# A change to a kernel

A Trainium2 kernel in raw Bass. Each change is traced through the code before it is run; then its result is given, and at the end why.

## The inputs

From the reference program:

~~~python
kernel_name = 'mk_adj_preln_d1_adj_r2_369c6d'
~~~

The reference program's inputs, by name, type and shape:

~~~text
x: float32 [64, 128, 128]
adj: float32 [64, 128, 128]
L0_gnn_w_se: float32 [3, 128]
L0_gnn_b_se: float32 [3]
L0_gnn_conv1_w: float32 [128, 128, 1]
L0_gnn_bn1_g: float32 [128]
L0_gnn_bn1_b: float32 [128]
L0_gnn_bn1_m: float32 [128]
L0_gnn_bn1_v: float32 [128]
L0_gnn_conv2_w: float32 [128, 128, 17]
L0_gnn_bn2_g: float32 [128]
L0_gnn_bn2_b: float32 [128]
L0_gnn_bn2_m: float32 [128]
L0_gnn_bn2_v: float32 [128]
L0_gnn_w_msg: float32 [128, 128]
L0_gnn_b_msg: float32 [128]
L0_gnn_w_ih: float32 [384, 256]
L0_gnn_b_ih: float32 [384]
L0_gnn_w_hh: float32 [384, 128]
L0_gnn_b_hh: float32 [384]
~~~

## The kernel

This version passes the check below. Parts that the changes do not touch are left out, as marked.

~~~python
from contextlib import ExitStack
import concourse.bass as bass
from concourse import mybir
F32 = mybir.dt.float32
F32R = mybir.dt.float32r
ALU = mybir.AluOpType
ACT = mybir.ActivationFunctionType
P = 128
NB = 64
GB = 8
CB = 4
NCH = GB // CB
NG = NB // GB
CW = CB * P
GW = GB * P
TAPS = 17
EPS = 1e-5
CPAD, UPAD, VPAD = P + 8, P // 2 + 4, P // 4 + 4
HALF, QUART = P // 2, P // 4
ORDER = "bac"
LEN1 = {"a": (TAPS + 1) // 2, "b": (TAPS + 1) // 2, "c": TAPS // 2}
def sub_taps():
    at, out = 0, []
    for u in ORDER:
        for v in ORDER:
            n = LEN1[u] // 2 if v == "c" else (LEN1[u] + 1) // 2
            out.append((at, n))
            at += n
    return out, at
SUBS, NT = sub_taps()
CONV1, MSG = NT, NT + 1
def IH(gate, part):
    return NT + 2 + 2 * gate + part
def HH(gate):
    return NT + 8 + gate
SE = NT + 11
NBLK = NT + 12
R, Z, N = 0, 1, 2
Z_BANK = (6, 2)
S_ROWS = (0, 32, 64)
SK = 67
(G1, G2, B1, B2, M1, M2, V1, V2, BIR, BIZ, BIN, BHR, BHZ, BHN,
 SC1, SC2, C1B, C2B, HR, HZ, HN, T1) = range(22)
def gnn_kernel(nc, x, adj, w_se, b_se, conv1_w, bn1_g, bn1_b, bn1_m, bn1_v, conv2_w, bn2_g, bn2_b,
               bn2_m, bn2_v, w_msg, b_msg, w_ih, b_ih, w_hh, b_hh, out):
    ctx = ExitStack()
    with ctx:
        def sb(name, shape, dt=F32):
            return ctx.enter_context(nc.sbuf_tensor(name, shape, dt))
        def sem(name):
            return ctx.enter_context(nc.semaphore(name))
        ident = sb("ident", [P, P])
        par = sb("par", [P, 24])
        se_b = sb("se_b", [SK, 1])
# ... lines 55 to 82 left out
        left = sb("left", [SK, GB, P])
        right = sb("right", [SK, GB, P])
# ... lines 85 to 91 left out
        def cut(width, which):
            a = spans[which]
            spans[which] += width
            assert spans[which] <= 9216
            return scratch[:, a:a + width]
# ... lines 97 to 99 left out
        w1_raw, msg_raw, se_raw = cut(P, 0), cut(P, 0), cut(P, 0)
# ... lines 101 to 108 left out
        gr = [cut(CW, 1) for _ in range(NCH)]
        gz = [cut(CW, 1) for _ in range(NCH)]
        gw = [cut(CW, 1) for _ in range(NCH)]
        bank = [ctx.enter_context(nc.psum_tensor(f"bank{i}", [P, CW], F32)) for i in range(8)]
        w1_landed, w_landed, se_landed, c2_landed = (
            sem("w1_landed"), sem("w_landed"), sem("se_landed"), sem("c2_landed"))
        bn_landed, gb_landed, bm_landed = sem("bn_landed"), sem("gb_landed"), sem("bm_landed")
        x_landed = [sem(f"x_landed{c}") for c in range(NCH)]
        xres_landed = [sem(f"xres_landed{c}") for c in range(NCH)]
        mask_landed = sem("mask_landed")
        out_stored = [sem(f"out_stored{c}") for c in range(NCH)]
        pool_set, pool_par, ident_ready = sem("pool_set"), sem("pool_par"), sem("ident_ready")
        pads_set, bias_set, w1_scaled, f1_ac, f1_b, fs_b, fs_ac = (
            sem("pads_set"), sem("bias_set"), sem("w1_scaled"), sem("f1_ac"), sem("f1_b"), sem("fs_b"),
            sem("fs_ac"))
        wt_ps, wt_hi_ready, wt_lo_ready = sem("wt_ps"), sem("wt_hi_ready"), sem("wt_lo_ready")
# ... lines 125 to 128 left out
        conv1_ps, c_ready, u_ready, t_ready, v_hi_ready, v_lob_ready, v_loac_ready = (
            sem("conv1_ps"), sem("c_ready"), sem("u_ready"), sem("t_ready"), sem("v_hi_ready"),
            sem("v_lob_ready"), sem("v_loac_ready"))
        conv2_ps, mbs_ready, m_ready, p_ready, y_ready, xc_hi_ready, xc_lo_ready = (
            sem("conv2_ps"), sem("mbs_ready"), sem("m_ready"), sem("p_ready"), sem("y_ready"),
            sem("xc_hi_ready"), sem("xc_lo_ready"))
        s_ps, s_ready, sq_ready, dist_ps, e_ready, a_ready = (
            sem("s_ps"), sem("s_ready"), sem("sq_ready"), sem("dist_ps"),
            sem("e_ready"), sem("a_ready"))
        at_ps, at_ready, msg_ps, msg_sum_ready, msg_ready = (
            sem("at_ps"), sem("at_ready"), sem("msg_ps"), sem("msg_sum_ready"), sem("msg_ready"))
        nmp_ps, n_hi_ready, n_lo_ready = sem("nmp_ps"), sem("n_hi_ready"), sem("n_lo_ready")
        ghn_ps, r_ps, gin_ps, z_ps, ghn_ready, r_ready, z_ready = (
            sem("ghn_ps"), sem("r_ps"), sem("gin_ps"), sem("z_ps"), sem("ghn_ready"), sem("r_ready"),
# ... lines 143 to 149 left out
        def tap1(u, k):
            return f1["a" if u == "b" and k >= LEN1["c"] else u][:, k, :]
        def tap2(u, v, k):
            if v == "b" and 2 * k + 1 < LEN1[u]:
                return fs[u][:, k, :]
            return tap1(u, 2 * k + (v == "c"))
# ... lines 156 to 160 left out
        lots = [list(range(i, min(i + CB, NBLK))) for i in range(NT, NBLK, CB)]
        plain = len(lots)
        assert plain == 3 and lots[0][0] == CONV1
        lots[0], lots[1] = lots[1], lots[0]
        lots += [list(range(i, min(i + CB, NT))) for i in range(0, NT, CB)]
        assert len(lots) == plain + 10
        LOT_BANK = (2, 3, 4) + (7, 3, 0, 1) * 3
        def vec(a):
            return a.rearrange("(p a) -> p a", a=1)
        def v_src(q):
            u, v = ORDER[q // 3], ORDER[q % 3]
            if v != "b":
                return vt[:, 2 * (q // 3) + (v == "c"), :, :]
            return u_view(u, -1, 1 + QUART, 1)
        def u_view(u, first, count, phase):
            if u == "b":
                a = 2 * (2 * first + phase) + 1 + 4
                return cp[:, :, a:a + 4 * (count - 1) + 1:4]
            a = 2 * first + phase + 2
            return (ua if u == "a" else uc)[:, :, a:a + 2 * (count - 1) + 1:2]
        block = ctx.enter_context(nc.Block())
        @block.sync
        def _(sp):
            def load_x(g, c):
                sp.dma_start(xin[:, c], x_v[NCH * g + c]).then_inc(x_landed[c], 16)
            def load_mask(g):
                sp.dma_start(mask, adj_v[g]).then_inc(mask_landed, 16)
            for c in range(NCH):
                load_x(0, c)
            sp.dma_start(w1_raw, conv1_w.rearrange("o c k -> o (c k)")).then_inc(w1_landed, 16)
            sp.dma_start(ih_raw, w_ih.rearrange("(g p) (k c) -> p g k c", g=3, k=2)).then_inc(w_landed, 16)
            sp.dma_start(w2, conv2_w).then_inc(c2_landed, 16)
            sp.dma_start(hh_raw, w_hh.rearrange("(g p) c -> p g c", g=3)).then_inc(w_landed, 16)
            sp.dma_start(msg_raw, w_msg).then_inc(w_landed, 16)
            sp.wait_ge(pool_set, 2)
            for r in S_ROWS:
                sp.dma_start(se_raw[r:r + 3, :], w_se).then_inc(se_landed, 16)
            for r in S_ROWS:
                sp.dma_start(se_b[r:r + 3, :], vec(b_se)).then_inc(se_landed, 16)
            sp.dma_start(bm[:], b_msg.partition_broadcast(P)).then_inc(bm_landed, 16)
            sp.wait_ge(hn_ready, NCH)
            for c in range(NCH):
                load_x(1, c)
            sp.wait_ge(f1_ac, 2)
            load_mask(0)
            def body(g, ahead, ahead2):
                for c in range(NCH):
                    previous(sp, out_ready, NCH * g)
                    sp.dma_start(xres[:, c], x_v[NCH * g + c]).then_inc(xres_landed[c], 16)
                if ahead:
                    sp.wait_ge(a_ready, NCH * g + NCH)
                    load_mask(g + 1)
                if ahead2:
                    sp.wait_ge(hn_ready, NCH * g + 2 * NCH)
                    for c in range(NCH):
                        load_x(g + 2, c)
                for c in range(NCH):
                    sp.wait_ge(out_ready, NCH * g + c + 1)
                    sp.dma_start(out_v[NCH * g + c], outb[:, c]).then_inc(out_stored[c], 16)
            body(0, True, True)
            with sp.Fori(1, NG - 2) as g:
                body(g, True, True)
            body(NG - 2, True, False)
            body(NG - 1, False, False)
            for c in range(NCH):
                sp.wait_ge(out_stored[c], 16 * NG)
        @block.gpsimd
        def _(pool):
            pool.memset(se_raw, 0.0).then_inc(pool_set, 1)
            pool.memset(se_b[:], 0.0).then_inc(pool_set, 1)
            pool.memset(ident[:], 0.0).then_inc(pool_set, 1)
            pool.memset(neg_half[:], -0.5).then_inc(pool_set, 1)
            pool.memset(right[:], 0.0).then_inc(pool_set, 1)
            pool.wait_ge(pool_set, 5)
            pool.affine_select(out=ident[:], in_=ident[:], compare_op=ALU.not_equal, fill=1.0, base=0,
                               pattern=[[-1, P]], channel_multiplier=1).then_inc(ident_ready, 1)
            pool.wait_ge(ident_ready, 1)
            pool.memset(right[64:67], -0.5).then_inc(pool_set, 1)
            def ln_scale(n):
                pool.wait_ge(vpe_ready, n)
                pool.tensor_tensor(rstd[:], vpe[:], neg_half[:], ALU.pow).then_inc(rstd_ready, 1)
            def cols(i):
                return par[:, i:i + 2]
            pool.wait_ge(pool_set, 6)
            pool.wait_ge(bn_landed, 8 * 16)
            pool.tensor_scalar(cols(V1), cols(V1), EPS, None, ALU.add).then_inc(pool_par, 1)
            pool.wait_ge(pool_par, 1)
            pool.tensor_tensor(cols(SC1), cols(V1), neg_half[:, 0:2], ALU.pow).then_inc(pool_par, 1)
            pool.wait_ge(pool_par, 2)
            pool.tensor_tensor(cols(SC1), cols(SC1), cols(G1), ALU.mult).then_inc(pool_par, 1)
            ln_scale(1)
            pool.wait_ge(pool_par, 3)
            pool.tensor_tensor(cols(C1B), cols(M1), cols(SC1), ALU.mult).then_inc(pool_par, 1)
            pool.wait_ge(pool_par, 4)
            pool.tensor_tensor(cols(C1B), cols(B1), cols(C1B), ALU.subtract).then_inc(pool_par, 1)
            pool.wait_ge(f1_ac, 2)
            for u in "ac":
                h = LEN1[u] // 2
                pool.tensor_tensor(fs[u], f1[u][:, 0:2 * h:2, :], f1[u][:, 1:2 * h:2, :],
                                   ALU.add).then_inc(fs_ac, 1)
            def level1(g):
                pool.wait_ge(c_ready, NCH * g + NCH)
                previous(pool, t_ready, 6 * g)
                previous(pool, v_hi_ready, 9 * g)
                n = UPAD - 1
                pool.tensor_tensor(ua[:, :, 0:n], cp[:, :, 0:2 * n:2], cp[:, :, 1:2 * n:2],
                                   ALU.subtract).then_inc(u_ready, 1)
                pool.tensor_tensor(uc[:, :, 0:n], cp[:, :, 2:2 * n + 2:2], cp[:, :, 1:2 * n:2],
                                   ALU.subtract).then_inc(u_ready, 1)
            def v_low(g, q):
                pool.wait_ge(v_hi_ready, 9 * g + q + 1)
                pool.tensor_tensor(v_lo[:, q, :, 1:QUART + 2], v_src(q), v_hi[:, q, :, 1:QUART + 2],
                                   ALU.subtract).then_inc(v_loac_ready, 1)
            def body(g, ahead):
                level1(g)
                for q in range(3, 6):
                    v_low(g, q)
                for c in range(NCH):
                    cs = slice(c * CB, (c + 1) * CB)
                    pool.wait_ge(e_ready, NCH * g + c + 1)
                    if c == 0:
                        pool.wait_ge(mask_landed, 16 * g + 16)
                    pool.tensor_tensor(aff[:, cs, :], aff[:, cs, :], mask[:, cs, :],
                                       ALU.mult).then_inc(a_ready, 1)
                for q in range(6, 9):
                    v_low(g, q)
                if ahead:
                    ln_scale(g + 2)
                pool.wait_ge(m_ready, 6 * g + 2)
                hv = hf[:].rearrange("p (b j t) -> p b j t", j=HALF, t=2)
                previous(pool, y_ready, 2 * g)
                pool.tensor_tensor(pa, hv[:, :, :, 0], mb[:], ALU.add).then_inc(p_ready, 1)
                pool.tensor_tensor(pc, hv[:, :, :, 1], mb[:], ALU.add).then_inc(p_ready, 1)
                for c in range(NCH):
                    pool.wait_ge(cand_ready, NCH * g + c + 1)
                    previous(pool, ot_ps, NCH * g)
                    pool.tensor_tensor(gw[c], hf2[:, c * CW:(c + 1) * CW], gn[c],
                                       ALU.subtract).then_inc(diff_ready, 1)
            body(0, True)
            with pool.Fori(1, NG - 1) as g:
                body(g, True)
            body(NG - 1, False)
        @block.scalar
        def _(act):
            for i, p in ((V1, bn1_v), (V2, bn2_v), (G1, bn1_g), (G2, bn2_g), (M1, bn1_m), (M2, bn2_m),
                         (B1, bn1_b), (B2, bn2_b)):
                act.dma_start(par[:, i:i + 1], vec(p)).then_inc(bn_landed, 16)
            for i in range(3):
                act.dma_start(par[:, BIR + i:BIR + i + 1], vec(b_ih[i * P:(i + 1) * P])).then_inc(gb_landed, 16)
                act.dma_start(par[:, BHR + i:BHR + i + 1], vec(b_hh[i * P:(i + 1) * P])).then_inc(gb_landed, 16)
            def h_rows(g, c, first=False):
                cs = slice(c * CW, (c + 1) * CW)
                act.wait_ge(ht_ps, NCH * g + c + 1)
                if not first:
                    previous(act, hf2_ready, g)
                    previous(act, p_ready, 2 * g)
                    act.wait_ge(msg_ps, NCH * g)
                    act.wait_ge(h_used, NCH * (g - 1) + c + 1)
                act.activation(hf[:, cs], bank[c][:], ACT.Relu).then_inc(hf_ready, 1)
                act.activation(h_hi[:, cs], bank[c][:], ACT.Relu).then_inc(h_hi_ready, 1)
            def lot_high(n):
                lot = lots[n]
                act.wait_ge(wt_ps, n + 1)
                w, src = len(lot), bank[LOT_BANK[n]]
                if MSG in lot:
                    a = (MSG - lot[0]) * P
                    act.activation(wt_msg[:], src[:, a:a + P], ACT.Copy)
                act.activation(wt_hi[:, lot[0]:lot[0] + w, :], src[:, 0:w * P], ACT.Copy).then_inc(wt_hi_ready, 1)
            def v_high(g, q):
                u, v = ORDER[q // 3], ORDER[q % 3]
                if v != "b":
                    act.wait_ge(t_ready, 6 * g + 2 * (q // 3) + (v == "c") + 1)
                elif u != "b":
                    act.wait_ge(u_ready, 2 * g + "ac".index(u) + 1)
                else:
                    act.wait_ge(c_ready, NCH * g + NCH)
                previous(act, conv2_ps, 9 * g)
                act.activation(v_hi[:, q, :, 1:QUART + 2], v_src(q), ACT.Copy).then_inc(v_hi_ready, 1)
            def m_shared(g, u):
                act.wait_ge(conv2_ps, 9 * g + 3 * u + 1)
                previous(act, m_ready, 6 * g + 2 * u)
                src = bank[0][:, 0:GB * QUART].rearrange("p (b l) -> p b l", l=QUART)
                if u == 0:
                    act.activation(mbs[:], src, ACT.Identity, bias=par[:, C2B:C2B + 1]).then_inc(mbs_ready, 1)
                else:
                    act.activation(mbs[:], src, ACT.Copy).then_inc(mbs_ready, 1)
            def at_rows(g, c):
                act.wait_ge(at_ps, NCH * g + c + 1)
                act.activation(aff_t[:, c * CB:(c + 1) * CB, :], bank[3][:], ACT.Copy).then_inc(at_ready, 1)
            def n_high(g, c):
                act.wait_ge(nmp_ps, NCH * g + c + 1)
                act.activation(n_hi[:, c * CW:(c + 1) * CW], bank[6 + c][:], ACT.Copy).then_inc(n_hi_ready, 1)
            def squares(g, c):
                act.wait_ge(s_ps, NCH * g + c + 1)
                for dst, r in ((right, 32), (left, 64)):
                    act.activation(dst[r:r + 3, c * CB:(c + 1) * CB, :], bank[4 + c][r:r + 3, :], ACT.Square,
                                   bias=se_b[r:r + 3, 0:1]).then_inc(sq_ready, 1)
            def head(g):
                for c in range(NCH):
                    act.wait_ge(conv1_ps, NCH * g + c + 1)
                    previous(act, u_ready, 2 * g)
                    previous(act, v_lob_ready, 3 * g)
                    act.activation(cp[:, c * CB:(c + 1) * CB, 4:4 + P],
                                   bank[c][:].rearrange("p (b n) -> p b n", n=P), ACT.Relu,
                                   bias=par[:, C1B:C1B + 1]).then_inc(c_ready, 1)
                v_high(g, 0)
                squares(g, 0)
                v_high(g, 1)
                v_high(g, 2)
                squares(g, 1)
            def body(g, ahead):
                v_high(g, 3)
                for c in range(NCH):
                    act.wait_ge(msg_sum_ready, NCH * g + c + 1)
                    m = msg[:, c * CB:(c + 1) * CB, :]
                    act.activation(m, m, ACT.Relu).then_inc(msg_ready, 1)
                m_shared(g, 0)
                v_high(g, 4)
                v_high(g, 5)
                previous(act, diff_ready, NCH * g)
                act.activation(hf2[:], hf[:], ACT.Copy).then_inc(hf2_ready, 1)
                for c in range(NCH):
                    act.wait_ge(dist_ps, NCH * g + c + 1)
                    act.activation(aff[:, c * CB:(c + 1) * CB, :], bank[4 + c][:], ACT.Exp,
                                   scale=2.0).then_inc(e_ready, 1)
                for q in range(6, 9):
                    v_high(g, q)
                m_shared(g, 1)
                at_rows(g, 0)
                at_rows(g, 1)
                m_shared(g, 2)
                n_high(g, 0)
                n_high(g, 1)
                for c in range(NCH):
                    act.wait_ge(y_ready, 2 * g + 2)
                    cs = slice(c * CW, (c + 1) * CW)
                    act.activation(xc_hi[:, cs], y[:, cs], ACT.Relu).then_inc(xc_hi_ready, 1)
                for c in range(NCH):
                    previous(act, o_ready, NCH * g)
                    act.wait_ge(ghn_ps, NCH * g + c + 1)
                    act.activation(gn[c], bank[3][:], ACT.Identity, bias=par[:, HN:HN + 1],
                                   scale=0.5).then_inc(ghn_ready, 1)
                    if ahead:
                        h_rows(g + 1, c)
                    act.wait_ge(r_ps, NCH * g + c + 1)
                    act.activation(gr[c], bank[4][:], ACT.Tanh, bias=par[:, HR:HR + 1],
                                   scale=0.5).then_inc(r_ready, 1)
                    act.wait_ge(v_ready, NCH * g + c + 1)
                    act.activation(gn[c], gn[c], ACT.Tanh, bias=par[:, BIN:BIN + 1]).then_inc(cand_ready, 1)
                    act.wait_ge(z_ps, NCH * g + c + 1)
                    act.activation(gz[c], bank[Z_BANK[c]][:], ACT.Tanh, bias=par[:, HZ:HZ + 1],
                                   scale=0.5).then_inc(z_ready, 1)
                if ahead:
                    head(g + 1)
            act.wait_ge(pool_par, 3)
            act.wait_ge(c2_landed, 16)
            w2k = w2.rearrange("p c k -> p k c")
            for i, u in enumerate("ac"):
                act.activation(f1[u], w2k[:, i:TAPS:2, :], ACT.Copy, scale=par[:, SC2:SC2 + 1]).then_inc(f1_ac, 1)
            for n in range(plain):
                lot_high(n)
            for c in range(NCH):
                h_rows(0, c, first=True)
            act.wait_ge(pads_set, 8)
            act.wait_ge(bias_set, 3)
            act.wait_ge(pool_set, 6)
            act.wait_ge(pool_par, 5)
            act.wait_ge(se_landed, 6 * 16)
            head(0)
            for n in range(plain, len(lots)):
                lot_high(n)
            body(0, True)
            with act.Fori(1, NG - 1) as g:
                body(g, True)
            body(NG - 1, False)
        @block.vector
        def _(dve):
            def ln_stats(g):
                for c in range(NCH):
                    dve.wait_ge(x_landed[c], 16 * g + 16)
                    for b in range(CB):
                        last = dve.bn_stats(stats[:, c * CB + b, :], xin[:, c, b, :])
                last.then_inc(stats_ready, 1)
            def ln_moments(g):
                for b in range(GB):
                    last = dve.bn_aggr(mv[:, b, :], stats[:, b, :])
                last.then_inc(mv_ready, 1)
                dve.wait_ge(mv_ready, g + 1)
                previous(dve, rstd_ready, g)
                dve.tensor_scalar(vpe[:], mv[:, :, 1], EPS, None, ALU.add).then_inc(vpe_ready, 1)
            def ln_rows(g):
                dve.wait_ge(rstd_ready, g + 1)
                previous(dve, ht_ps, NCH * g)
                for b in range(GB):
                    c, i = b // CB, b % CB
                    last = dve.tensor_scalar(hn[:, c, i, :], xin[:, c, i, :], mv[:, b, 0:1], rstd[:, b:b + 1],
                                             ALU.subtract, ALU.mult)
                    if i == CB - 1:
                        last.then_inc(hn_ready, 1)
            def h_low(g, c):
                cs = slice(c * CW, (c + 1) * CW)
                dve.wait_ge(h_hi_ready, NCH * g + c + 1)
                dve.tensor_tensor(h_lo[:, cs], hf[:, cs], h_hi[:, cs], ALU.subtract).then_inc(h_lo_ready, 1)
            dve.memset(cp[:, :, 0:4], 0.0).then_inc(pads_set, 1)
            dve.memset(cp[:, :, 4 + P:CPAD], 0.0).then_inc(pads_set, 1)
            for v in (v_hi, v_lo):
                dve.memset(v[:, :, :, 0:1].bitcast(F32), 0.0).then_inc(pads_set, 1)
                dve.memset(v[:, :, :, QUART + 2:VPAD].bitcast(F32), 0.0).then_inc(pads_set, 1)
            dve.memset(left[:], 0.0).then_inc(pads_set, 1)
            dve.wait_ge(pads_set, 7)
            dve.memset(left[32:35], -0.5).then_inc(pads_set, 1)
            ln_stats(0)
            dve.wait_ge(stats_ready, 1)
            ln_moments(0)
            dve.wait_ge(pool_par, 3)
            dve.wait_ge(w1_landed, 16)
            dve.tensor_scalar(w1_raw, w1_raw, par[:, SC1:SC1 + 1], None, ALU.mult).then_inc(w1_scaled, 1)
            ln_rows(0)
            dve.wait_ge(gb_landed, 6 * 16)
            dve.tensor_tensor(par[:, HR:HR + 2], par[:, BIR:BIR + 2], par[:, BHR:BHR + 2],
                              ALU.add).then_inc(bias_set, 1)
            dve.tensor_scalar(par[:, HN:HN + 1], par[:, BHN:BHN + 1], 0.5, None, ALU.mult).then_inc(bias_set, 1)
            dve.wait_ge(bias_set, 2)
            dve.tensor_scalar(par[:, HR:HR + 2], par[:, HR:HR + 2], 0.5, None, ALU.mult).then_inc(bias_set, 1)
            def lot_low(n):
                lot = lots[n]
                dve.wait_ge(wt_hi_ready, n + 1)
                w = len(lot)
                bs = slice(lot[0], lot[0] + w)
                dve.tensor_tensor(wt_lo[:, bs, :], bank[LOT_BANK[n]][:, 0:w * P].rearrange("p (b c) -> p b c", c=P),
                                  wt_hi[:, bs, :], ALU.subtract).then_inc(wt_lo_ready, 1)
            def level2(g, u):
                name = ORDER[u]
                if name == "b":
                    dve.wait_ge(c_ready, NCH * g + NCH)
                else:
                    dve.wait_ge(u_ready, 2 * g + "ac".index(name) + 1)
                previous(dve, v_hi_ready, 9 * g)
                previous(dve, v_loac_ready, 6 * g)
                n = QUART + 1
                odd = u_view(name, -1, n, 1)
                dve.tensor_tensor(vt[:, 2 * u], u_view(name, -1, n, 0), odd, ALU.subtract).then_inc(t_ready, 1)
                dve.tensor_tensor(vt[:, 2 * u + 1], u_view(name, 0, n, 0), odd, ALU.subtract).then_inc(t_ready, 1)
            def join(g, u):
                dst = (mb, ma, mc)[u]
                dst = dst[:].rearrange("p b (l t) -> p b l t", t=2)
                dve.wait_ge(mbs_ready, 3 * g + u + 1)
                for t in range(2):
                    dve.wait_ge(conv2_ps, 9 * g + 3 * u + 2 + t)
                    if u == 0 and t == 0:
                        previous(dve, p_ready, 2 * g)
                    src = bank[1 + t][:, 0:GB * QUART].rearrange("p (b l) -> p b l", l=QUART)
                    dve.tensor_tensor(dst[:, :, :, t], src, mbs[:], ALU.add).then_inc(m_ready, 1)
            def join_y(g, t):
                dve.wait_ge(m_ready, 6 * g + 4 + 2 * t)
                dve.wait_ge(p_ready, 2 * g + t + 1)
                yv = y.rearrange("p (b j t) -> p b j t", j=HALF, t=2)
                dve.tensor_tensor(yv[:, :, :, t], (ma, mc)[t][:], (pa, pc)[t], ALU.add).then_inc(y_ready, 1)
            def side_rows(g, c):
                dve.wait_ge(s_ps, NCH * g + c + 1)
                for side in (left, right):
                    dve.tensor_scalar(side[0:3, c * CB:(c + 1) * CB, :],
                                      bank[4 + c][0:3, :].rearrange("p (b n) -> p b n", n=P),
                                      se_b[0:3, 0:1], None, ALU.add).then_inc(s_ready, 1)
            def v_low(g, q):
                dve.wait_ge(v_hi_ready, 9 * g + q + 1)
                dve.tensor_tensor(v_lo[:, q, :, 1:QUART + 2], v_src(q), v_hi[:, q, :, 1:QUART + 2],
                                  ALU.subtract).then_inc(v_lob_ready, 1)
            def head(g):
                level2(g, 0)
                v_low(g, 0)
                side_rows(g, 0)
                v_low(g, 1)
                v_low(g, 2)
                side_rows(g, 1)
            def body(g, ahead):
                def n_low(c):
                    cs = slice(c * CW, (c + 1) * CW)
                    dve.wait_ge(n_hi_ready, NCH * g + c + 1)
                    dve.tensor_tensor(n_lo[:, cs], bank[6 + c][:], n_hi[:, cs], ALU.subtract).then_inc(n_lo_ready, 1)
                level2(g, 1)
                for c in range(NCH):
                    dve.wait_ge(msg_ps, NCH * g + c + 1)
                    dve.tensor_tensor(msg[:, c * CB:(c + 1) * CB, :],
                                      bank[Z_BANK[c]][:].rearrange("p (b d) -> p b d", d=P),
                                      bm[:].unsqueeze(1).broadcast_to([P, CB, P]), ALU.add).then_inc(msg_sum_ready, 1)
                level2(g, 2)
                if ahead:
                    ln_stats(g + 1)
                    dve.wait_ge(stats_ready, g + 2)
                join(g, 0)
                if ahead:
                    ln_moments(g + 1)
                join(g, 1)
                if ahead:
                    ln_rows(g + 1)
                join_y(g, 0)
                n_low(0)
# ... lines 559 to 566 left out
                def reset(c):
                    dve.wait_ge(r_ready, NCH * g + c + 1)
                    dve.scalar_tensor_tensor(out=gn[c], in0=gr[c], scalar=1.0, in1=gn[c], op0=ALU.add,
                                             op1=ALU.mult).then_inc(rg_ready, 1)
                    dve.wait_ge(rg_ready, NCH * g + c + 1)
                    dve.wait_ge(gin_ps, NCH * g + c + 1)
                    dve.tensor_tensor(gn[c], bank[5][:], gn[c], ALU.add).then_inc(v_ready, 1)
                def update(c):
                    dve.wait_ge(z_ready, NCH * g + c + 1)
                    dve.wait_ge(diff_ready, NCH * g + c + 1)
                    dve.scalar_tensor_tensor(out=gw[c], in0=gz[c], scalar=1.0, in1=gw[c], op0=ALU.add,
                                             op1=ALU.mult).then_inc(zd_ready, 1)
                    dve.wait_ge(zd_ready, NCH * g + c + 1)
                    dve.scalar_tensor_tensor(out=gw[c], in0=gw[c], scalar=0.5, in1=gn[c], op0=ALU.mult,
                                             op1=ALU.add).then_inc(o_ready, 1)
                def residual(c):
                    dve.wait_ge(ot_ps, NCH * g + c + 1)
                    dve.wait_ge(xres_landed[c], 16 * g + 16)
                    previous(dve, out_stored[c], 16 * g)
                    dve.tensor_tensor(outb[:, c], bank[7][:].rearrange("p (b n) -> p b n", n=P), xres[:, c],
                                      ALU.add).then_inc(out_ready, 1)
                if ahead:
                    h_low(g + 1, 0)
# ... lines 590 to 604 left out
            n = LEN1["c"]
            dve.tensor_tensor(f1["b"][:, 0:n, :], f1["a"][:, 0:n, :], f1["c"], ALU.add).then_inc(f1_b, 1)
            dve.wait_ge(f1_b, 1)
            dve.tensor_tensor(fs["b"], f1["b"][:, 0:n:2, :], f1["b"][:, 1:n:2, :], ALU.add).then_inc(fs_b, 1)
            dve.wait_ge(se_landed, 6 * 16)
            dve.wait_ge(bm_landed, 16)
            dve.wait_ge(pads_set, 8)
            head(0)
            for n in range(plain, len(lots)):
                lot_low(n)
            body(0, True)
            with dve.Fori(1, NG - 1) as g:
                body(g, True)
            body(NG - 1, False)
        @block.tensor
        def _(pe):
            def three(dst, blk, hi, lo, start, stop):
                pe.matmul(dst, wt_hi[:, blk, :], hi, start=start, stop=False)
                pe.matmul(dst, wt_hi[:, blk, :], lo, start=False, stop=False)
                return pe.matmul(dst, wt_lo[:, blk, :], hi, start=False, stop=stop)
            def h_transpose(g, c):
                pe.wait_ge(hn_ready, NCH * g + c + 1)
                previous(pe, mbs_ready, 3 * g) if c == 0 else previous(pe, m_ready, 6 * g)
                for b in range(CB):
                    last = pe.transpose(bank[c][:, b * P:(b + 1) * P], hn[:, c, b, :], ident[:])
                last.then_inc(ht_ps, 1)
            def lot_transpose(n):
                if n > plain:
                    before = [m for m in range(n) if LOT_BANK[m] == LOT_BANK[n]]
                    if before:
                        pe.wait_ge(wt_lo_ready, before[-1] + 1)
                    else:
                        pe.wait_ge(c_ready, NCH)
                for i, blk in enumerate(lots[n]):
                    last = pe.transpose(bank[LOT_BANK[n]][:, i * P:(i + 1) * P], blocks[blk], ident[:])
                last.then_inc(wt_ps, 1)
            def sub_conv(g, q):
                at, n = SUBS[q]
                u, v = q // 3, q % 3
                if u == 0:
                    pe.wait_ge(v_lob_ready, 3 * g + q + 1)
                    if v == 2:
                        pe.wait_ge(msg_sum_ready, NCH * g + NCH)
                else:
                    pe.wait_ge(v_loac_ready, 6 * g + q - 2)
                    if v == 0:
                        previous(pe, mbs_ready, 3 * g + u)
                    else:
                        pe.wait_ge(m_ready, 6 * g + 2 * (u - 1) + v)
                dst = bank[v][:, 0:GB * QUART].rearrange("p (b l) -> p b l", l=QUART)
                for i in range(n):
                    last = three(dst, at + i, v_hi[:, q, :, i:i + QUART], v_lo[:, q, :, i:i + QUART],
                                 i == 0, i == n - 1)
                last.then_inc(conv2_ps, 1)
            def gates(g, c, ahead):
                cs = slice(c * CW, (c + 1) * CW)
                h = (h_hi[:, cs], h_lo[:, cs])
                nm = (n_hi[:, cs], n_lo[:, cs])
                xc = (xc_hi[:, cs], xc_lo[:, cs])
                pe.wait_ge(at_ready, NCH * g + NCH) if c == 0 else previous(pe, ghn_ready, NCH * g + c)
                three(bank[3][:], HH(N), *h, True, True).then_inc(ghn_ps, 1)
                pe.wait_ge(e_ready, NCH * g + NCH) if c == 0 else previous(pe, r_ready, NCH * g + c)
                three(bank[4][:], HH(R), *h, True, False)
                pe.wait_ge(m_ready, 6 * g + 6) if c else pe.wait_ge(n_lo_ready, NCH * g + 1)
                zb = bank[Z_BANK[c]][:]
                three(zb, HH(Z), *h, True, False).then_inc(h_used, 1)
                if ahead:
                    h_transpose(g + 1, c)
# ... lines 673 to 678 left out
                pe.wait_ge(xc_lo_ready, NCH * g + c + 1)
                three(bank[4][:], IH(R, 0), *xc, False, True).then_inc(r_ps, 1)
                three(bank[5][:], IH(N, 0), *xc, False, True).then_inc(gin_ps, 1)
                three(zb, IH(Z, 0), *xc, False, True).then_inc(z_ps, 1)
            def out_transpose(g, c):
                pe.wait_ge(o_ready, NCH * g + c + 1)
                if c:
                    previous(pe, out_ready, NCH * g + c)
                for b in range(CB):
                    last = pe.transpose(bank[7][:, b * P:(b + 1) * P], gw[c][:, b * P:(b + 1) * P], ident[:])
                last.then_inc(ot_ps, 1)
            def a_transpose(g, c):
                pe.wait_ge(a_ready, NCH * g + c + 1)
                previous(pe, ghn_ready, NCH * g) if c == 0 else pe.wait_ge(at_ready, NCH * g + c)
                for b in range(CB):
                    last = pe.transpose(bank[3][:, b * P:(b + 1) * P], aff[:, c * CB + b, :], ident[:])
                last.then_inc(at_ps, 1)
# ... lines 696 to 704 left out
            def head(g):
                for c in range(NCH):
                    cs = slice(c * CW, (c + 1) * CW)
                    pe.wait_ge(h_lo_ready, NCH * g + c + 1)
                    three(bank[c][:], CONV1, h_hi[:, cs], h_lo[:, cs], True, True).then_inc(conv1_ps, 1)
                for c in range(NCH):
                    cs = slice(c * CW, (c + 1) * CW)
                    previous(pe, r_ready, NCH * g) if c == 0 else previous(pe, v_ready, NCH * g)
                    dst = bank[4 + c][0:96, :]
                    pe.matmul(dst, wt_hi[:, SE, 0:96], h_hi[:, cs], start=True, stop=False)
                    pe.matmul(dst, wt_hi[:, SE, 0:96], h_lo[:, cs], start=False, stop=False)
                    pe.matmul(dst, wt_lo[:, SE, 0:96], h_hi[:, cs], start=False, stop=True).then_inc(s_ps, 1)
                for c in range(NCH):
                    previous(pe, z_ready, NCH * (g - 1) + c + 1)
                    for b in range(CB):
                        hs = slice((c * CB + b) * P, (c * CB + b + 1) * P)
                        last = pe.matmul(bank[Z_BANK[c]][:, b * P:(b + 1) * P], hf[:, hs], wt_msg[:],
                                         start=True, stop=True)
                    last.then_inc(msg_ps, 1)
            def distance(g, c):
                pe.wait_ge(s_ready, 2 * (NCH * g + c + 1))
                pe.wait_ge(sq_ready, 2 * (NCH * g + c + 1))
                for b in range(CB):
                    last = pe.matmul(bank[4 + c][:, b * P:(b + 1) * P], left[:, c * CB + b, :],
                                     right[:, c * CB + b, :], start=True, stop=True)
                last.then_inc(dist_ps, 1)
            def body(g, ahead):
                for q in range(9):
                    sub_conv(g, q)
                    if q == 1:
                        distance(g, 0)
                        distance(g, 1)
                    if q in (4, 5):
                        a_transpose(g, q - 4)
                    if q in (6, 7):
                        gather(g, q - 6)
                gates(g, 0, ahead)
                gates(g, 1, ahead)
                out_transpose(g, 0)
                if ahead:
                    head(g + 1)
                out_transpose(g, 1)
# ... lines 747 to 750 left out
            lot_transpose(1)
            pe.wait_ge(se_landed, 6 * 16)
            lot_transpose(2)
            for c in range(NCH):
                h_transpose(0, c)
            pe.wait_ge(wt_lo_ready, plain)
            head(0)
            for n in range(plain, len(lots)):
                if n == plain:
                    pe.wait_ge(fs_b, 1)
                if n == plain + 3:
                    pe.wait_ge(fs_ac, 2)
                lot_transpose(n)
            pe.wait_ge(wt_lo_ready, len(lots))
            pe.wait_ge(pads_set, 8)
            pe.wait_ge(pool_set, 6)
            body(0, True)
            with pe.Fori(1, NG - 1) as g:
                body(g, True)
            body(NG - 1, False)
def previous(engine, semaphore, count):
    if not isinstance(count, int) or count > 0:
        engine.wait_ge(semaphore, count)
_INS = ["x", "adj", "w_se", "b_se", "conv1_w", "bn1_g", "bn1_b", "bn1_m", "bn1_v", "conv2_w", "bn2_g", "bn2_b",
        "bn2_m", "bn2_v", "w_msg", "b_msg", "w_ih", "b_ih", "w_hh", "b_hh"]
def kernel(**inputs):
# ... lines 777 to 781 left out
    for name in _INS:
        a = np.ascontiguousarray(inputs[name if name in ("x", "adj") else "L0_gnn_" + name])
        arrays[f"in_{name}"] = a
        args.append(nc.dram_tensor(f"in_{name}", a.shape, mybir.dt.from_np(a.dtype), kind="ExternalInput").ap())
    out = nc.dram_tensor("out", (NB, P, P), F32, kind="ExternalOutput").ap()
# ... lines 787 to 789 left out
~~~

## The check

Each version is built for the chip and then run in the instruction-level simulator with its race detector on. The run must end, and the outputs must be finite and agree with the reference within bounds. A version can fail by a data race, a semaphore race, a deadlock, NaN or inf, wrong values, a read of memory that it has not written, or a refusal by the build. The simulator fills memory that was never written with NaN and refuses most reads of bytes that still belong to an earlier tile.

## Change 1, to the kernel above

~~~diff
--- before.py
+++ after.py
@@ -112,7 +112,7 @@
         bank = [ctx.enter_context(nc.psum_tensor(f"bank{i}", [P, CW], F32)) for i in range(8)]
         w1_landed, w_landed, se_landed, c2_landed = (
             sem("w1_landed"), sem("w_landed"), sem("se_landed"), sem("c2_landed"))
-        bn_landed, gb_landed, bm_landed = sem("bn_landed"), sem("gb_landed"), sem("bm_landed")
+        bn_landed, bn_off_landed, gb_landed, bm_landed = sem("bn_landed"), sem("bn_off_landed"), sem("gb_landed"), sem("bm_landed")
         x_landed = [sem(f"x_landed{c}") for c in range(NCH)]
         xres_landed = [sem(f"xres_landed{c}") for c in range(NCH)]
         mask_landed = sem("mask_landed")
@@ -132,8 +132,8 @@
         conv2_ps, mbs_ready, m_ready, p_ready, y_ready, xc_hi_ready, xc_lo_ready = (
             sem("conv2_ps"), sem("mbs_ready"), sem("m_ready"), sem("p_ready"), sem("y_ready"),
             sem("xc_hi_ready"), sem("xc_lo_ready"))
-        s_ps, s_ready, sq_ready, dist_ps, e_ready, a_ready = (
-            sem("s_ps"), sem("s_ready"), sem("sq_ready"), sem("dist_ps"),
+        s_ps, s_ready, side_ready, dist_ps, e_ready, a_ready = (
+            sem("s_ps"), sem("s_ready"), sem("side_ready"), sem("dist_ps"),
             sem("e_ready"), sem("a_ready"))
         at_ps, at_ready, msg_ps, msg_sum_ready, msg_ready = (
             sem("at_ps"), sem("at_ready"), sem("msg_ps"), sem("msg_sum_ready"), sem("msg_ready"))
@@ -164,7 +164,10 @@
         lots[0], lots[1] = lots[1], lots[0]
         lots += [list(range(i, min(i + CB, NT))) for i in range(0, NT, CB)]
         assert len(lots) == plain + 10
-        LOT_BANK = (2, 3, 4) + (7, 3, 0, 1) * 3
+        LOT_BANK = (2, 3, 4, 7, 3, 0, 1, 7) + (3, 7, 3, 7, 3)
+        EARLY = plain + 5
+        def lot_of(blk):
+            return plain + blk // CB
         def vec(a):
             return a.rearrange("(p a) -> p a", a=1)
         def v_src(q):
@@ -192,11 +195,9 @@
             sp.dma_start(w2, conv2_w).then_inc(c2_landed, 16)
             sp.dma_start(hh_raw, w_hh.rearrange("(g p) c -> p g c", g=3)).then_inc(w_landed, 16)
             sp.dma_start(msg_raw, w_msg).then_inc(w_landed, 16)
-            sp.wait_ge(pool_set, 2)
-            for r in S_ROWS:
-                sp.dma_start(se_raw[r:r + 3, :], w_se).then_inc(se_landed, 16)
-            for r in S_ROWS:
-                sp.dma_start(se_b[r:r + 3, :], vec(b_se)).then_inc(se_landed, 16)
+            for i in range(3):
+                sp.dma_start(par[:, BIR + i:BIR + i + 1], vec(b_ih[i * P:(i + 1) * P])).then_inc(gb_landed, 16)
+                sp.dma_start(par[:, BHR + i:BHR + i + 1], vec(b_hh[i * P:(i + 1) * P])).then_inc(gb_landed, 16)
             sp.dma_start(bm[:], b_msg.partition_broadcast(P)).then_inc(bm_landed, 16)
             sp.wait_ge(hn_ready, NCH)
             for c in range(NCH):
@@ -234,6 +235,9 @@
             pool.wait_ge(pool_set, 5)
             pool.affine_select(out=ident[:], in_=ident[:], compare_op=ALU.not_equal, fill=1.0, base=0,
                                pattern=[[-1, P]], channel_multiplier=1).then_inc(ident_ready, 1)
+            for r in S_ROWS:
+                pool.dma_start(se_raw[r:r + 3, :], w_se).then_inc(se_landed, 16)
+                pool.dma_start(se_b[r:r + 3, :], vec(b_se)).then_inc(se_landed, 16)
             pool.wait_ge(ident_ready, 1)
             pool.memset(right[64:67], -0.5).then_inc(pool_set, 1)
             def ln_scale(n):
@@ -242,14 +246,15 @@
             def cols(i):
                 return par[:, i:i + 2]
             pool.wait_ge(pool_set, 6)
-            pool.wait_ge(bn_landed, 8 * 16)
+            ln_scale(1)
+            pool.wait_ge(bn_landed, 4 * 16)
             pool.tensor_scalar(cols(V1), cols(V1), EPS, None, ALU.add).then_inc(pool_par, 1)
             pool.wait_ge(pool_par, 1)
             pool.tensor_tensor(cols(SC1), cols(V1), neg_half[:, 0:2], ALU.pow).then_inc(pool_par, 1)
             pool.wait_ge(pool_par, 2)
             pool.tensor_tensor(cols(SC1), cols(SC1), cols(G1), ALU.mult).then_inc(pool_par, 1)
-            ln_scale(1)
             pool.wait_ge(pool_par, 3)
+            pool.wait_ge(bn_off_landed, 4 * 16)
             pool.tensor_tensor(cols(C1B), cols(M1), cols(SC1), ALU.mult).then_inc(pool_par, 1)
             pool.wait_ge(pool_par, 4)
             pool.tensor_tensor(cols(C1B), cols(B1), cols(C1B), ALU.subtract).then_inc(pool_par, 1)
@@ -271,7 +276,7 @@
                 pool.wait_ge(v_hi_ready, 9 * g + q + 1)
                 pool.tensor_tensor(v_lo[:, q, :, 1:QUART + 2], v_src(q), v_hi[:, q, :, 1:QUART + 2],
                                    ALU.subtract).then_inc(v_loac_ready, 1)
-            def body(g, ahead):
+            def body(g, ahead, first=False):
                 level1(g)
                 for q in range(3, 6):
                     v_low(g, q)
@@ -286,6 +291,8 @@
                     v_low(g, q)
                 if ahead:
                     ln_scale(g + 2)
+                if first:
+                    pool.wait_ge(wt_ps, len(lots))
                 pool.wait_ge(m_ready, 6 * g + 2)
                 hv = hf[:].rearrange("p (b j t) -> p b j t", j=HALF, t=2)
                 previous(pool, y_ready, 2 * g)
@@ -296,18 +303,16 @@
                     previous(pool, ot_ps, NCH * g)
                     pool.tensor_tensor(gw[c], hf2[:, c * CW:(c + 1) * CW], gn[c],
                                        ALU.subtract).then_inc(diff_ready, 1)
-            body(0, True)
+            body(0, True, first=True)
             with pool.Fori(1, NG - 1) as g:
                 body(g, True)
             body(NG - 1, False)
         @block.scalar
         def _(act):
-            for i, p in ((V1, bn1_v), (V2, bn2_v), (G1, bn1_g), (G2, bn2_g), (M1, bn1_m), (M2, bn2_m),
-                         (B1, bn1_b), (B2, bn2_b)):
+            for i, p in ((V1, bn1_v), (V2, bn2_v), (G1, bn1_g), (G2, bn2_g)):
                 act.dma_start(par[:, i:i + 1], vec(p)).then_inc(bn_landed, 16)
-            for i in range(3):
-                act.dma_start(par[:, BIR + i:BIR + i + 1], vec(b_ih[i * P:(i + 1) * P])).then_inc(gb_landed, 16)
-                act.dma_start(par[:, BHR + i:BHR + i + 1], vec(b_hh[i * P:(i + 1) * P])).then_inc(gb_landed, 16)
+            for i, p in ((M1, bn1_m), (M2, bn2_m), (B1, bn1_b), (B2, bn2_b)):
+                act.dma_start(par[:, i:i + 1], vec(p)).then_inc(bn_off_landed, 16)
             def h_rows(g, c, first=False):
                 cs = slice(c * CW, (c + 1) * CW)
                 act.wait_ge(ht_ps, NCH * g + c + 1)
@@ -350,11 +355,13 @@
             def n_high(g, c):
                 act.wait_ge(nmp_ps, NCH * g + c + 1)
                 act.activation(n_hi[:, c * CW:(c + 1) * CW], bank[6 + c][:], ACT.Copy).then_inc(n_hi_ready, 1)
-            def squares(g, c):
+            def side_rows(g, c):
                 act.wait_ge(s_ps, NCH * g + c + 1)
-                for dst, r in ((right, 32), (left, 64)):
-                    act.activation(dst[r:r + 3, c * CB:(c + 1) * CB, :], bank[4 + c][r:r + 3, :], ACT.Square,
-                                   bias=se_b[r:r + 3, 0:1]).then_inc(sq_ready, 1)
+                for dst, r, func in ((right, 32, ACT.Square), (left, 64, ACT.Square), (right, 0, ACT.Identity)):
+                    if r == 0:
+                        act.wait_ge(s_ready, NCH * g + c + 1)
+                    act.activation(dst[r:r + 3, c * CB:(c + 1) * CB, :], bank[4 + c][r:r + 3, :], func,
+                                   bias=se_b[r:r + 3, 0:1]).then_inc(side_ready, 1)
             def head(g):
                 for c in range(NCH):
                     act.wait_ge(conv1_ps, NCH * g + c + 1)
@@ -364,12 +371,15 @@
                                    bank[c][:].rearrange("p (b n) -> p b n", n=P), ACT.Relu,
                                    bias=par[:, C1B:C1B + 1]).then_inc(c_ready, 1)
                 v_high(g, 0)
-                squares(g, 0)
+                side_rows(g, 0)
                 v_high(g, 1)
                 v_high(g, 2)
-                squares(g, 1)
-            def body(g, ahead):
+                side_rows(g, 1)
+            def body(g, ahead, first=False):
                 v_high(g, 3)
+                if first:
+                    for n in range(EARLY, EARLY + 2):
+                        lot_high(n)
                 for c in range(NCH):
                     act.wait_ge(msg_sum_ready, NCH * g + c + 1)
                     m = msg[:, c * CB:(c + 1) * CB, :]
@@ -385,6 +395,9 @@
                                    scale=2.0).then_inc(e_ready, 1)
                 for q in range(6, 9):
                     v_high(g, q)
+                if first:
+                    for n in range(EARLY + 2, len(lots)):
+                        lot_high(n)
                 m_shared(g, 1)
                 at_rows(g, 0)
                 at_rows(g, 1)
@@ -412,13 +425,13 @@
                                    scale=0.5).then_inc(z_ready, 1)
                 if ahead:
                     head(g + 1)
+            for n in range(plain):
+                lot_high(n)
             act.wait_ge(pool_par, 3)
             act.wait_ge(c2_landed, 16)
             w2k = w2.rearrange("p c k -> p k c")
             for i, u in enumerate("ac"):
                 act.activation(f1[u], w2k[:, i:TAPS:2, :], ACT.Copy, scale=par[:, SC2:SC2 + 1]).then_inc(f1_ac, 1)
-            for n in range(plain):
-                lot_high(n)
             for c in range(NCH):
                 h_rows(0, c, first=True)
             act.wait_ge(pads_set, 8)
@@ -427,9 +440,9 @@
             act.wait_ge(pool_par, 5)
             act.wait_ge(se_landed, 6 * 16)
             head(0)
-            for n in range(plain, len(lots)):
+            for n in range(plain, EARLY):
                 lot_high(n)
-            body(0, True)
+            body(0, True, first=True)
             with act.Fori(1, NG - 1) as g:
                 body(g, True)
             body(NG - 1, False)
@@ -472,10 +485,10 @@
             ln_stats(0)
             dve.wait_ge(stats_ready, 1)
             ln_moments(0)
+            ln_rows(0)
             dve.wait_ge(pool_par, 3)
             dve.wait_ge(w1_landed, 16)
             dve.tensor_scalar(w1_raw, w1_raw, par[:, SC1:SC1 + 1], None, ALU.mult).then_inc(w1_scaled, 1)
-            ln_rows(0)
             dve.wait_ge(gb_landed, 6 * 16)
             dve.tensor_tensor(par[:, HR:HR + 2], par[:, BIR:BIR + 2], par[:, BHR:BHR + 2],
                               ALU.add).then_inc(bias_set, 1)
@@ -518,10 +531,9 @@
                 dve.tensor_tensor(yv[:, :, :, t], (ma, mc)[t][:], (pa, pc)[t], ALU.add).then_inc(y_ready, 1)
             def side_rows(g, c):
                 dve.wait_ge(s_ps, NCH * g + c + 1)
-                for side in (left, right):
-                    dve.tensor_scalar(side[0:3, c * CB:(c + 1) * CB, :],
-                                      bank[4 + c][0:3, :].rearrange("p (b n) -> p b n", n=P),
-                                      se_b[0:3, 0:1], None, ALU.add).then_inc(s_ready, 1)
+                dve.tensor_scalar(left[0:3, c * CB:(c + 1) * CB, :],
+                                  bank[4 + c][0:3, :].rearrange("p (b n) -> p b n", n=P),
+                                  se_b[0:3, 0:1], None, ALU.add).then_inc(s_ready, 1)
             def v_low(g, q):
                 dve.wait_ge(v_hi_ready, 9 * g + q + 1)
                 dve.tensor_tensor(v_lo[:, q, :, 1:QUART + 2], v_src(q), v_hi[:, q, :, 1:QUART + 2],
@@ -533,22 +545,30 @@
                 v_low(g, 1)
                 v_low(g, 2)
                 side_rows(g, 1)
-            def body(g, ahead):
+            def body(g, ahead, first=False):
                 def n_low(c):
                     cs = slice(c * CW, (c + 1) * CW)
                     dve.wait_ge(n_hi_ready, NCH * g + c + 1)
                     dve.tensor_tensor(n_lo[:, cs], bank[6 + c][:], n_hi[:, cs], ALU.subtract).then_inc(n_lo_ready, 1)
-                level2(g, 1)
+                if first:
+                    level2(g, 1)
+                    for n in range(EARLY, EARLY + 2):
+                        lot_low(n)
                 for c in range(NCH):
                     dve.wait_ge(msg_ps, NCH * g + c + 1)
                     dve.tensor_tensor(msg[:, c * CB:(c + 1) * CB, :],
                                       bank[Z_BANK[c]][:].rearrange("p (b d) -> p b d", d=P),
                                       bm[:].unsqueeze(1).broadcast_to([P, CB, P]), ALU.add).then_inc(msg_sum_ready, 1)
+                if not first:
+                    level2(g, 1)
                 level2(g, 2)
                 if ahead:
                     ln_stats(g + 1)
                     dve.wait_ge(stats_ready, g + 2)
                 join(g, 0)
+                if first:
+                    for n in range(EARLY + 2, len(lots)):
+                        lot_low(n)
                 if ahead:
                     ln_moments(g + 1)
                 join(g, 1)
@@ -610,9 +630,9 @@
             dve.wait_ge(bm_landed, 16)
             dve.wait_ge(pads_set, 8)
             head(0)
-            for n in range(plain, len(lots)):
+            for n in range(plain, EARLY):
                 lot_low(n)
-            body(0, True)
+            body(0, True, first=True)
             with dve.Fori(1, NG - 1) as g:
                 body(g, True)
             body(NG - 1, False)
@@ -638,8 +658,10 @@
                 for i, blk in enumerate(lots[n]):
                     last = pe.transpose(bank[LOT_BANK[n]][:, i * P:(i + 1) * P], blocks[blk], ident[:])
                 last.then_inc(wt_ps, 1)
-            def sub_conv(g, q):
+            def sub_conv(g, q, first):
                 at, n = SUBS[q]
+                if first:
+                    pe.wait_ge(wt_lo_ready, lot_of(at + n - 1) + 1)
                 u, v = q // 3, q % 3
                 if u == 0:
                     pe.wait_ge(v_lob_ready, 3 * g + q + 1)
@@ -722,15 +744,20 @@
                                          start=True, stop=True)
                     last.then_inc(msg_ps, 1)
             def distance(g, c):
-                pe.wait_ge(s_ready, 2 * (NCH * g + c + 1))
-                pe.wait_ge(sq_ready, 2 * (NCH * g + c + 1))
+                pe.wait_ge(s_ready, NCH * g + c + 1)
+                pe.wait_ge(side_ready, 3 * (NCH * g + c + 1))
                 for b in range(CB):
                     last = pe.matmul(bank[4 + c][:, b * P:(b + 1) * P], left[:, c * CB + b, :],
                                      right[:, c * CB + b, :], start=True, stop=True)
                 last.then_inc(dist_ps, 1)
-            def body(g, ahead):
+            def body(g, ahead, first=False):
                 for q in range(9):
-                    sub_conv(g, q)
+                    sub_conv(g, q, first)
+                    if first:
+                        for n in {1: (0, 1), 2: (2,), 3: (3, 4)}.get(q, ()):
+                            lot_transpose(EARLY + n)
+                    if first and q == 4:
+                        pe.wait_ge(wt_lo_ready, len(lots))
                     if q == 1:
                         distance(g, 0)
                         distance(g, 1)
@@ -755,16 +782,16 @@
                 h_transpose(0, c)
             pe.wait_ge(wt_lo_ready, plain)
             head(0)
-            for n in range(plain, len(lots)):
+            for n in range(plain, EARLY):
                 if n == plain:
                     pe.wait_ge(fs_b, 1)
                 if n == plain + 3:
                     pe.wait_ge(fs_ac, 2)
                 lot_transpose(n)
-            pe.wait_ge(wt_lo_ready, len(lots))
+            pe.wait_ge(wt_lo_ready, EARLY)
             pe.wait_ge(pads_set, 8)
             pe.wait_ge(pool_set, 6)
-            body(0, True)
+            body(0, True, first=True)
             with pe.Fori(1, NG - 1) as g:
                 body(g, True)
             body(NG - 1, False)
~~~

### Trace

1. Hunks in order.
- `bn_off_landed` is added. `sq_ready` becomes `side_ready`.
- `LOT_BANK` is rewritten, `EARLY = plain + 5` and `lot_of` are added.
- sync: the `se_raw`/`se_b` loads and `wait_ge(pool_set, 2)` go, and the six gate-bias loads come in.
- gpsimd: it issues the six se loads. `ln_scale(1)` moves up, `bn_landed` is waited at 64, `bn_off_landed` at 64, and the first body waits `wt_ps` before `pa`/`pc`.
- scalar: the DMA list is split. `side_rows` also writes `right[0:3]`. Lots 0..2 come before `f1`, and lots 8..12 move into body(0).
- vector: `ln_rows(0)` is earlier and `side_rows` writes `left` only. `level2(g, 1)` goes after msg when not first, and `lot_low` 8..12 moves into body(0).
- tensor: `sub_conv` gets a lot wait when first. `distance` has new counts. Lots 8..12 are transposed after q=1, 2, 3, followed by a wait at q=4.

2. Start-up loads. `pool.wait_ge(pool_set, 5)` covers the memsets of `se_raw` and `se_b` before the DMAs overwrite rows. Six DMAs give `se_landed` 96. The tensor, scalar and vector queues each wait `6 * 16`. The gate biases land on six DMAs, and vector waits `gb_landed` 96. Scalar reads `par[:, BIN]` after `bias_set` 3, which follows that wait. V and G are four DMAs (64), M and B four (64). Each wait is the full total, so no partial completion can meet it. `cols(M1)` and `cols(B1)` are first read after the second wait.

3. Does moving `ln_scale(1)` and `ln_rows(0)` make a cycle? Pool waits `vpe_ready` 1. Vector gives it after `ln_stats(0)`, which needs x and its own memsets only. `neg_half` is covered by `pool_set` 6. Vector then waits `rstd_ready` 1, and later `pool_par` 3, which pool reaches from `bn_landed` alone. Neither waits back.

4. Scalar now does `lot_high(0..2)` before `f1`. These need `wt_ps` 1..3. `lot_transpose` for n ≤ 3 has no bank wait. Lot 1 holds CONV1, whose `w1_scaled` needs `pool_par` 3 and `w1_landed`, nothing from `f1`. Lot 2 needs `se_landed`. The left-out lines 747 to 750 and 590 to 604 hold some waits, and the diff does not touch them. No printed line closes a loop; `f1_ac` reaches 2 afterwards, releasing pool, sync's mask load and `f1_b`.

5. Lot banks. Lots 3..12 use 7,3,0,1,7,3,7,3,7,3, and the tuple has 13 entries. Waits by `before[-1] + 1`: lot 4 waits 2, lots 5 and 6 wait `c_ready` 2, lot 7 waits 4, lot 8 waits 5, lot 9 waits 8, lot 10 waits 9, lot 11 waits 10, lot 12 waits 11. Each wait means that vector has read the older contents, and vector itself followed scalar through `wt_hi_ready`. So tensor never writes a bank still being read; the Trainium skill's PSUM page makes two engines on one bank and quadrant an error, so this matters. Banks 0 and 1 are clear before `sub_conv` by `wait_ge(wt_lo_ready, EARLY)`, i.e. 8.

6. Do the late lots meet other users of banks 3 and 7? `a_transpose(0)` writes bank 3 at q=4, after `wait_ge(wt_lo_ready, len(lots))`. `n_high` shows gather uses banks 6 and 7, at q=6, 7. msg uses 6 and 2, distance 4 and 5. Nothing overlaps.

7. Weights for `sub_conv`. With LEN1 9, 9, 8, SUBS is (0,5),(5,5),(10,4),(14,5),(19,5),(24,4),(28,4),(32,4),(36,4), and NT=40. The last blocks 4, 9, 13, 18, 23, 27, 31, 35, 39 are in lots 4, 5, 6, 7, 8, 9, 10, 11, 12, so waits are 5..13. At q=3 the need is 8, already met. q=4 reads blocks 19..23 and waits 9. All later ones follow the wait for 13. Every block is written before its read.

8. Deadlock in body(0)?
- Tensor: conv 0, 1, lots 8, 9, distance 0, 1, conv 2, lot 10, conv 3, lots 11, 12, conv 4.
- Scalar: `v_high(3)` (needs `u_ready` 1), lots 8, 9, the msg Relu, `m_shared(0)`, `v_high` 4, 5, Exp, `v_high` 6..8, lots 10..12.
- Vector: `level2(0,1)`, lots 8, 9, msg, `level2(0,2)`, stats, `join(0,0)`, lots 10..12.
- Conv 2 waits `msg_sum_ready` 2, which vector gives after lots 8, 9, already transposed. Lot 10 waits `wt_lo` 9: given. `join(0,0)` needs `conv2_ps` 3 and `mbs_ready` 1, both available after conv 2.
- Conv 3 needs `v_loac_ready` 1 and `mbs_ready` 1. Lot 12 needs `wt_lo` 11, from vector after the join. Scalar's `lot_high(10)` needs Exp (`dist_ps` 2, issued at q=1) and `t_ready` 5, 6 from `level2(0,2)`.
- Conv 4 needs `m_ready` 1 from that join. The wait for 13 is met by scalar and vector without conv 4. `m_shared(1)` comes after lot 12 on scalar and needs conv 3 and `m_ready` 2 from that join. The order closes.

9. Scratch aliasing. Span 0 raw weights, `f1` and `fs` are read by transposes as late as q=3, while span 1 overlays them; the layout is partly left out. Pool writes `pa` once `m_ready` is 2, possible after conv 2, with lots 11 and 12 still to be read. The line `pool.wait_ge(wt_ps, len(lots))` stands before it, and tensor gives 13 after the last transpose without needing `pa`. `y` waits `m_ready` 4, meaning conv 5, after the transposes. `gn`, `gr`, `gz`, `gw` come later still. The mask load waits `f1_ac` 2, as before, and `xres` was already loaded alongside the lots. Exp's write to `aff` is now earlier than the last lots; its allocation is not printed, so whether `aff` is a scratch cut is open.

10. Side rows. Vector reads `bank[4+c][0:3]` and gives `s_ready` once per chunk. Scalar waits `s_ready` c+1 before reading the same quadrant, while its squares read quadrants 1 and 2. That keeps two readers off one bank and quadrant. Cycle? Scalar's `v_high(0)` precedes `side_rows(0)`, and vector's `v_low(0)` needs just that. Before `side_rows(1)`, `v_high` 1, 2 are issued and vector's `v_low` 1, 2 are satisfied. Counts in `distance`: `s_ready` 1, 2 and `side_ready` 3, 6 for g=0; at g=3, 7, 8 and 21, 24; at g=7, 15, 16 and 45, 48. Scalar wrote three per chunk, so these match.
Rewriting `right[0:3]` for g+1 follows scalar's own wait on `dist_ps`, and initial zeros are covered by `pool_set` 6. Vector's `left` follows `s_ps` of g+1, behind distance g on tensor. Identity from PSUM with a [3,1] bias is legal and computes the same sum.

11. `level2(g, 1)` after msg for g ≥ 1: msg needs `msg_ps` from the previous head only. `t_ready` 3, 4 are first needed by `v_high(g, 4)`, after scalar's msg Relu and `m_shared(0)`. Conv 2 needs msg and the head's `v_lob_ready`, not `level2(g, 1)`. The increment order within `t_ready` stays 0, 1, 2 by u. No loop forms.

12. Weighing. Counts, banks and orders all close. The riskiest new access is pool's write of `pa` over weights still awaiting transpose, closed by `pool.wait_ge(wt_ps, len(lots))`. What remains is the unprinted scratch layout, chiefly `aff`. The forecast is that the version passes.

Verdict before the run: it passes the check (chance of passing: 84 in 100).

### Result

The version passed the check.

## Why change 1 passed

A near version failed with a data race:

~~~text
PsumBankConflict: PSUM bank conflict (core 0): DVE READ(bank4) and the earlier Activation READ(bank4) both use PSUM bank 4, partitions 0-31, and nothing orders them: the earlier instruction is Activation instruction #24 and engine DVE is only synchronized with Activation instructions through #21.
Prior Instruction I-368 : ACT Activation out=[dt.float32@right_set:[[1024, 3], [1, 512]]] in=[dt.float32@bank4_set:[[512, 3], [1, 512]], dt.float32@se_b_set:[[1, 3], [1, 1]], 1, 0] func=ActivationFunctionType.Identity  update:S[side_ready]++1
[cut]
~~~

From that version to this one:

~~~diff
--- before.py
+++ after.py
@@ -359,4 +359,6 @@
                 act.wait_ge(s_ps, NCH * g + c + 1)
                 for dst, r, func in ((right, 32, ACT.Square), (left, 64, ACT.Square), (right, 0, ACT.Identity)):
+                    if r == 0:
+                        act.wait_ge(s_ready, NCH * g + c + 1)
                     act.activation(dst[r:r + 3, c * CB:(c + 1) * CB, :], bank[4 + c][r:r + 3, :], func,
                                    bias=se_b[r:r + 3, 0:1]).then_inc(side_ready, 1)
~~~

The easiest place to break was the row group at partition 0. Vector's `side_rows` reads `bank[4 + c][0:3, :]`, and scalar's new third entry `(right, 0, ACT.Identity)` reads the same rows. In the near version both `side_rows` wait only for `s_ps`, which tensor gives once per chunk, so that wait does not order the two readers.

In this version `act.wait_ge(s_ready, NCH * g + c + 1)` stands before the Identity. Vector's `left` write carries the one `s_ready` increment of each chunk, so its bank read has finished first. The squares start at partitions 32 and 64, other quadrants, and need no such wait.

The near version lacks exactly those two lines. Its message names an Activation Identity reading `bank4` and writing `right` as instruction #24, with `S[side_ready]++1`, against a DVE read of partitions 0-31. DVE was synchronized with Activation only through #21. The DVE instruction is cut from the message and is likely the `tensor_scalar` in `side_rows`.

The deciding rule is in the message and in the Trainium skill's PSUM page: two engines on one bank and quadrant conflict, even when both only read. By that page the near version would raise PSUM_COLLISION on a chip if the reads overlap (not run).

The trace in hindsight. The forecast was right. Step 10 decided it: it named the shared quadrant and closed it with scalar's wait on `s_ready`; its counts recount correctly, as do the lot waits of steps 5 and 7. Step 12, however, ranked the write of `pa` as riskiest, not this read.

Step 3 is false in "which pool reaches from `bn_landed` alone": `ln_scale(1)` now comes first, so `pool_par` 3 also stands behind `vpe_ready` 1. Vector gives that before it waits, so there is still no cycle.

Step 5 is false in "Each wait means that vector has read the older contents": lots 5 and 6 wait for `c_ready` 2, which scalar gives after it has read banks 0 and 1. The banks are free all the same.

Step 9 is false in saying that pool could write `pa` with lots 11 and 12 still to be read, and step 12 repeats it. In body(0) pool's `ln_scale(g + 2)` stands before that write and waits `vpe_ready` 2. Vector gives that in `ln_moments(1)`, after `lot_low(12)`, which itself follows the last transpose. The wait for `wt_ps` is therefore a second guard, not the one that closes the hazard.

Step 9's overlay of scratch and its view of `aff` rested on left-out lines, and step 4 partly on left-out waits. The pass settles both doubts for the simulator only.

To carry over. When a PSUM read moves from one engine to another while the first keeps reading the same rows, check that a semaphore orders the two reads by bank and 32-partition quadrant; a shared wait on the producer does not.
